# A change to a kernel

A Trainium2 kernel in Tile for eight cores. Each change is traced through the code before it is run; then its result is given, and at the end why.

## The reference

~~~python
import numpy as np
import jax
import jax.numpy as jnp
def _softmax(x, axis=-1):
    return jax.nn.softmax(x, axis=axis)
def _gelu(x):
    return jax.nn.gelu(x, approximate=True)
def _silu(x):
    return jax.nn.silu(x)
def _sigmoid(x):
    return jax.nn.sigmoid(x)
def _layernorm(x, axis=-1, eps=1e-05):
    m = jnp.mean(x, axis=axis, keepdims=True)
    v = jnp.var(x, axis=axis, keepdims=True)
    return (x - m) / jnp.sqrt(v + eps)
def _scatter_add(tgt, idx, src, axis=0):
    return tgt.at[idx].add(src)
def _segment_sum(src, seg, n):
    return jax.ops.segment_sum(src, seg, n)
kernel_name = 'mk_pixart_resid_d1_seqx_r8_b65e8d'
def setup_float32(seed: int=0):
    np.random.seed(seed)
    _w = jnp.asarray
    def _rec_inputs():
        import jax
        import jax.numpy as jnp
        _rk = jax.random.key(0)
        x = 7.22e-05 + 1 * jax.random.normal(jax.random.fold_in(_rk, 1), (4, 512, 128), jnp.float32)
        _lenS = 512 - jax.random.randint(jax.random.fold_in(_rk, 7), (4,), 0, max(1, 512 // 4) + 1, jnp.int32)
        _lenS2 = 77 - jax.random.randint(jax.random.fold_in(_rk, 8), (4,), 0, max(1, 77 // 4) + 1, jnp.int32)
        _ctx_1024P = jax.random.normal(jax.random.fold_in(_rk, 11), (4, 16, 128), jnp.float32)
        _ctx_1024c = jax.random.dirichlet(jax.random.fold_in(_rk, 511), 0.3 * jnp.ones((16,), jnp.float32), (4, 77))
        _ctx_1024t = jnp.einsum('bsk,bkd->bsd', _ctx_1024c, _ctx_1024P)
        _ctx_1024t = _ctx_1024t * jax.lax.rsqrt(jnp.mean(jnp.square(_ctx_1024t)) + 1e-12) * 0.953939
        ctx_1024 = 4.13588e-05 + 0.999923 * (_ctx_1024t + 0.3 * jax.random.normal(jax.random.fold_in(_rk, 611), (4, 77, 128), jnp.float32))
        condB_tau = jax.random.uniform(jax.random.fold_in(_rk, 12), (4,), jnp.float32, 0.0, 1.45372)
        fside_BxS2_0 = 0.0088954 + 1.00633 * jax.random.normal(jax.random.fold_in(_rk, 13), (4, 77), jnp.float32)
        return (x, ctx_1024, condB_tau, fside_BxS2_0)
    x, ctx_1024, condB_tau, fside_BxS2_0 = _rec_inputs()
    def _L0_xcond_setup():
        import jax, jax.numpy as jnp
        import numpy as np
        D_MODEL = 128
        N_HEADS = 16
        key = jax.random.key(0)
        ks = jax.random.split(key, 16)
        B, L, S, D = (4, 256, 256, D_MODEL)
        inp = {'q': jax.random.normal(ks[0], (B, L, D), jnp.float32), 'k': jax.random.normal(ks[1], (B, S, D), jnp.float32), 'v': jax.random.normal(ks[2], (B, S, D), jnp.float32), 'tau': jax.random.uniform(ks[3], (B, 1), jnp.float32, 0.5, 1.5), 'delta': jax.random.normal(ks[4], (B, S), jnp.float32)}
        s = 1.0 / np.sqrt(D)
        inp['Wq'] = jax.random.normal(ks[5], (D, D), jnp.float32) * s
        inp['bq'] = jnp.zeros((D,), jnp.float32)
        inp['Wk'] = jax.random.normal(ks[6], (D, D), jnp.float32) * s
        inp['bk'] = jnp.zeros((D,), jnp.float32)
        inp['Wv'] = jax.random.normal(ks[7], (D, D), jnp.float32) * s
        inp['bv'] = jnp.zeros((D,), jnp.float32)
        inp['Wo'] = jax.random.normal(ks[8], (D, D), jnp.float32) * s
        inp['bo'] = jnp.zeros((D,), jnp.float32)
        return inp
    _L0_xcond_all = _L0_xcond_setup()
    _L0_xcond_in = {k: v for k, v in _L0_xcond_all.items() if k in ('Wq', 'bq', 'Wk', 'bk', 'Wv', 'bv', 'Wo', 'bo')}
    del _L0_xcond_all
    def _L0_ffn_setup():
        import jax, jax.numpy as jnp
        import numpy as np
        N_HEADS = 4
        key = jax.random.key(0)
        k1, k2, k3, k4 = jax.random.split(key, 4)
        dmodel, n_experts, expert_size = (128, 64, 128)
        B, S = (4, 256)
        x = jax.random.normal(k1, (B, S, dmodel), dtype=jnp.float32)
        expert_sel = jax.random.normal(k2, (n_experts, dmodel), dtype=jnp.float32) * dmodel ** (-0.5)
        keys = jax.random.normal(k3, (n_experts, dmodel, expert_size), dtype=jnp.float32) * dmodel ** (-0.5)
        values = jax.random.normal(k4, (n_experts, expert_size, dmodel), dtype=jnp.float32) * (n_experts * expert_size) ** (-0.5)
        return {'x': x, 'expert_sel': expert_sel, 'keys': keys, 'values': values}
    _L0_ffn_all = _L0_ffn_setup()
    _L0_ffn_in = {k: v for k, v in _L0_ffn_all.items() if k in ('expert_sel', 'keys', 'values')}
    del _L0_ffn_all
    return {'x': x, 'ctx_1024': ctx_1024, 'condB_tau': condB_tau, 'fside_BxS2_0': fside_BxS2_0, 'L0_xcond_Wq': _L0_xcond_in['Wq'], 'L0_xcond_bq': _L0_xcond_in['bq'], 'L0_xcond_Wk': _L0_xcond_in['Wk'], 'L0_xcond_bk': _L0_xcond_in['bk'], 'L0_xcond_Wv': _L0_xcond_in['Wv'], 'L0_xcond_bv': _L0_xcond_in['bv'], 'L0_xcond_Wo': _L0_xcond_in['Wo'], 'L0_xcond_bo': _L0_xcond_in['bo'], 'L0_ffn_expert_sel': _L0_ffn_in['expert_sel'], 'L0_ffn_keys': _L0_ffn_in['keys'], 'L0_ffn_values': _L0_ffn_in['values']}
def reference_float32(x, ctx_1024, condB_tau, fside_BxS2_0, L0_xcond_Wq, L0_xcond_bq, L0_xcond_Wk, L0_xcond_bk, L0_xcond_Wv, L0_xcond_bv, L0_xcond_Wo, L0_xcond_bo, L0_ffn_expert_sel, L0_ffn_keys, L0_ffn_values):
    import jax
    import jax.numpy as jnp
    def _L0_xcond_ref(q, k, v, tau, delta, Wq, bq, Wk, bk, Wv, bv, Wo, bo):
        import jax, jax.numpy as jnp
        import numpy as np
        D_MODEL = 128
        N_HEADS = 16
        B, L, D = q.shape
        S = k.shape[1]
        H = N_HEADS
        E = D // H
        qh = (q @ Wq.T + bq).reshape(B, L, H, E)
        kh = (k @ Wk.T + bk).reshape(B, S, H, E)
        vh = (v @ Wv.T + bv).reshape(B, S, H, E)
        scale = 1.0 / np.sqrt(E).astype(np.float32)
        scores = jnp.einsum('blhe,bshe->bhls', qh, kh)
        scores = scores * tau[:, None, None, :] + delta[:, None, None, :]
        a = jax.nn.softmax(scale * scores, axis=-1)
        out = jnp.einsum('bhls,bshd->blhd', a, vh).reshape(B, L, D)
        return out @ Wo.T + bo
    def _L0_ffn_ref(x, expert_sel, keys, values):
        import jax, jax.numpy as jnp
        import numpy as np
        N_HEADS = 4
        B, S, d = x.shape
        n_experts = keys.shape[0]
        xf = x.reshape(-1, d)
        N = xf.shape[0]
        logits = xf @ expert_sel.T
        sel = jax.nn.sigmoid(logits)
        sel_val, sel_idx = jax.lax.top_k(sel, N_HEADS)
        gates = jnp.zeros((N, n_experts), dtype=x.dtype)
        gates = gates.at[jnp.arange(N)[:, None], sel_idx].set(sel_val)
        h = jnp.einsum('nd,kde->nke', xf, keys)
        scores = jax.nn.relu(h) * gates[:, :, None]
        out = jnp.einsum('nke,kev->nv', scores, values)
        return out.reshape(B, S, -1)
    x = x + _L0_xcond_ref(_layernorm(x, axis=-1), ctx_1024, ctx_1024, condB_tau[:, None], fside_BxS2_0, L0_xcond_Wq, L0_xcond_bq, L0_xcond_Wk, L0_xcond_bk, L0_xcond_Wv, L0_xcond_bv, L0_xcond_Wo, L0_xcond_bo)
    x = x + _L0_ffn_ref(_layernorm(x, axis=-1), L0_ffn_expert_sel, L0_ffn_keys, L0_ffn_values)
    return x
_drawn_inputs = setup_float32
def setup_float32(seed=0):
    import zlib
    import numpy as np
    out = dict(_drawn_inputs(seed))
    spreads = {'L0_xcond_bq': (0.0, 0.283),
     'L0_xcond_bk': (0.0, 0.8),
     'L0_xcond_bv': (0.0, 0.1),
     'L0_xcond_bo': (0.0, 0.1)}
    factors = {}
    for name, (base, spread) in spreads.items():
        noise = np.random.default_rng([zlib.crc32(name.encode()), seed]).standard_normal(out[name].shape)
        drawn = base * np.exp(spread * noise) if base else spread * noise
        out[name] = jnp.asarray(drawn.astype(out[name].dtype))
    for name, factor in factors.items():
        out[name] = (out[name] * factor).astype(out[name].dtype)
    return out
def setup_inputs():
    return {k: jnp.asarray(v).astype(jnp.bfloat16) for k, v in setup_float32(0).items()}
def reference(**inputs):
    out = reference_float32(**{k: v.astype(jnp.float32) for k, v in inputs.items()})
    return jax.tree.map(lambda v: v.astype(jnp.bfloat16), out)
~~~

## The kernel

This version passes the check below.

~~~python
import math
import re
from contextlib import ExitStack
import concourse.tile as tile
from concourse import mybir, bass
from concourse.libnrt import PhysicalAddress, get_dma_mask_from_physical, logical_to_physical_core_id
BF = mybir.dt.bfloat16
F32 = mybir.dt.float32
ACT = mybir.ActivationFunctionType
OP = mybir.AluOpType
AX = mybir.AxisListType
BATCH = ("core_a", "core_b")
CORES = ("core_a", "core_b", "hbm")
NQ = 16
H0 = [0, 1, 3, 4, 5]
CR = [128, 128, 128, 128, 104]
SC = 1.0 / math.sqrt(8.0)
NS, NH = 6, 4
ORDER = """
11G 37D 1S 0G 5S 38D 41D 149D 40D 3S 48A 39G 89D 43D 150A 17S 151A 21S 19S f19 63P0 f1 61P1 9G 153D 7S 64D 62A 13G f6
65P2 90A 44D 15S 91A 152D 68P3 92D 154P4 66D 29G 27S 155D 49G 35S 47G 23S f3 71P5 45A 42D 46G 94P1 74P0 95A 75A 72D 67D
156P2 69A 157D 52G 53G 81P4 98P1 158P0 162P0 50G 96P5 25S 159A 55G 85P2 70D 160P1 163D 161D 99A 97A 73A 168P2 166P3
102P0 86A 169D 167D 164P3 103D 31S 100P1 165A 51G 101D 76P2 170P1 77D 172P3 171A 79P0 78D 175P0 108P1 173A 80A 93G 178P3
83P5 106P2 176A 179A 104P2 105A 57G 109D 174P3 177P 107D 180P 110P1 112P1 181D 113A 111D 84D 182D 115P0 183P0 116A 184D
118P3 185P2 119A 33S 187A 114P1 117P 87P 88G 186A 120P 189P3 121D 192A 122D 190P5 193A 195A 196A 194D 277P2 278D 301P1
297P0 123P0 325P3 124D 197A 321P2 298A 198D 125P3 82D 131P 199D 127A 200P2 326A 305P0 129P1 132A 322A 293P3 302D 201D
126D 220P1 202S 130P0 306D 134D 191P 133A 294A 236P2 204G 221D 317P0 212P3 135A 329P1 138D 237A 136A 213A 318D 205G
256P2 59G 330D 273P0 137A 139D 248P3 309P1 257A 140P4 274A 249D 281P2 310A 285P0 286N 289P3 282A 290A 141D 244P1 275D
276P 228P2 142S 279D 280P 229A 232P3 283D 284P 287D 291D 288P 264P0 245A 303D 233A 295D 292P 299D 208P2 296P 268P1 265A
209N 216P3 206G 307D 260P0 269A 300P 144G 304P 224P1 311D 214D 217N 225A 210D 211P 145G 313P2 146G 218D 222D 215P 207G
319D 308P 314A 333P3 219P 147G 223P 261A 312P 234D 226D 240P1 315D 227P 238D 316P 320P 331D 252P2 323D 230D 324P 241A
253N 231P 148G 235P 327D 328P 239P 242D 246D 250D 334A 254D 243P 247P 266G 332P 251P 258D 262D 335D 255P 259P 263P 336P
270D 267P 271P 337D 272D
"""
def input_shard_spec():
    return {
        "x": (BATCH, "hbm", None),
        "ctx_1024": (BATCH, None, None),
        "condB_tau": (BATCH,),
        "fside_BxS2_0": (BATCH, None),
        "L0_ffn_keys": (CORES, None, None),
        "L0_ffn_values": (CORES, None, None),
    }
class Op:
    def __init__(self, name, eng, fn, deps, lat, take, free, part, bank):
        self.name, self.eng, self.fn, self.lat, self.take, self.free, self.part, self.bank = name, eng, fn, lat, take, free, part, bank
        self.deps = [d for d in deps if d is not None]
def kernel(tc, ins, outs):
    nc = tc.nc
    out = outs[0]
    V, A, P, PL = nc.vector, nc.scalar, nc.tensor, nc.gpsimd
    ops = []
    def add(name, eng, dur, fn, deps=(), lat=None, take=None, free=None, part=None, ps=None):
        if isinstance(eng, dict):
            g = fn
        else:
            eng = {eng: dur}
            g = (lambda on: fn()) if fn else None
        bank = [b for b in [free if any(e != "NONE" for e in eng) else None, *(ps if isinstance(ps, list) else [ps])] if b]
        op = Op(name, eng, g, deps, lat, take, free, part, bank)
        op.index = len(ops)
        ops.append(op)
        return op
    with tc.sbuf_pool(name="sb", bufs=1) as sb, tc.psum_pool(name="psum", bufs=1) as psum, ExitStack() as stack:
        T = {}
        SLOT = [0]
        hb = [psum.tile([128, 512], F32, name=f"hb{i}") for i in range(4)]
        sm = [psum.tile([128, 512], F32, name=f"sm{i}") for i in range(3)]
        acc = psum.tile([128, 512], F32, name="acc")
        def hbank(name):
            T[name] = hb[SLOT[0]]
            return T[name]
        def sbank(name, dt=F32):
            k = SLOT[0]
            p = sm[k % 3][:, (k // 3) * 256:(k // 3 + 1) * 256]
            T[name] = p if dt == F32 else p.bitcast(dt)
            return T[name]
        def row(ap):
            return ap.rearrange("(a b) -> a b", a=1)
        xs = sb.tile([128, 2, 128], BF, name="xs")
        ctx = sb.tile([77, 128], BF, name="ctx")
        wraw = {n: sb.tile([128, 128], BF, name="w" + n) for n in "qkvo"}
        sel = sb.tile([64, 128], BF, name="sel")
        bor = sb.tile([1, 256], BF, name="bor")
        boc = sb.tile([128, 1], BF, name="boc")
        colt = sb.tile([64, 1], F32, name="colt")
        colk = sb.tile([64, 2], F32, name="colk")
        colq = sb.tile([64, 2], F32, name="colq")
        colv = sb.tile([128, 1], F32, name="colv")
        colo = sb.tile([128, 1], F32, name="colo")
        KA = sb.tile([73, 1256], BF, name="KA")
        mk = [sb.tile([128, 4, 128], BF, name=f"mk{h}") for h in range(2)]
        mvl = [sb.tile([128, 4, 128], BF, name=f"mvl{h}") for h in range(2)]
        kch = [sb.tile([128, 8, 4, 128], BF, name=f"kc{h}") for h in range(2)]
        vch = [sb.tile([128, 8, 4, 128], BF, name=f"vc{h}") for h in range(2)]
        ident = sb.tile([128, 128], BF, name="ident")
        cmat = sb.tile([128, 128], BF, name="cmat")
        psel = sb.tile([64, 2, 2, 8, 4], BF, name="psel")
        eps = sb.tile([128, 1], F32, name="eps")
        ones = sb.tile([128, 128], BF, name="ones")
        warm = sb.tile([128, 256], BF, name="warm")
        mask8 = sb.tile([64, 8], BF, name="mask8")
        hm = sb.tile([128, 5, 3], BF, name="hm")
        ctxF = sb.tile([128, 640], BF, name="ctxF")
        mask = sb.tile([64, 8, 77], BF, name="mask")
        VA = sb.tile([128, 2, 5, 3, 9], BF, name="VA")
        QA = sb.tile([73, 2, 2, 128], BF, name="QA")
        NM = sb.tile([128, 2, 2, 73], BF, name="NM")
        gath = sb.tile([128, 2, 8, 128], BF, name="gath")
        mv = sb.tile([128, 2, 2], F32, name="mv")
        rstd = sb.tile([128, 2], F32, name="rstd")
        xc = [sb.tile([128, 128], BF, name=f"xc{j}") for j in range(2)]
        xn = [sb.tile([128, 128], BF, name=f"xn{j}") for j in range(2)]
        st = sb.tile([128, 2, 6], F32, name="st")
        ctxT = sb.tile([128, 77], BF, name="ctxT")
        wT = {n: sb.tile([128, 128], BF, name="wT" + n) for n in "qkvo"}
        woC = sb.tile([128, 128], BF, name="woC")
        selT = sb.tile([128, 128], BF, name="selT")
        xnT = [sb.tile([128, 128], BF, name=f"xnT{j}") for j in range(2)]
        kb = [sb.tile([64, 77], BF, name=f"kb{g}") for g in range(2)]
        xcT = [sb.tile([128, 128], BF, name=f"xcT{j}") for j in range(2)]
        grow = [sb.tile([1, 64 * 128], BF, name=f"grow{j}") for j in range(2)]
        R = [[sb.tile([128, 512], BF, name=f"R{j}_{q}") for q in range(NQ)] for j in range(2)]
        osb = [sb.tile([128, 128], BF, name=f"osb{j}") for j in range(2)]
        def evac(name, dst, src, deps, n=128, bias=None, **kw):
            def f(on):
                d, s_ = dst(), src()
                if on == "ACT":
                    A.copy(d, s_) if bias is None else A.activation(d, s_, ACT.Identity, bias=bias)
                elif bias is None:
                    V.tensor_copy(d, s_)
                else:
                    V.tensor_scalar(d, s_, bias, None, OP.add)
            ta, td = 0.052 + n / 1200, n / 960
            if bias is not None:
                ta, td = ta + 0.09, td + 0.06
            return add(name, {"ACT": ta, "DVE": td}, None, f, deps, **kw)
        def ld(name, dst, src, dur=0.01, eng="SP"):
            e = {"SP": nc.sync, "POOL": PL}[eng]
            o = add("i_" + name, eng, 0.38 if eng == "SP" else 0.5, lambda: e.dma_start(out=dst, in_=src), lat=1.0)
            return add("l_" + name, "DMAQ", dur, None, [o])
        def transp(name, src, deps, n=128, m=128):
            def f():
                p = sbank(name, BF)
                P.transpose(p[0:m, 0:n], src, ident[0:n, 0:n])
            return add(name, "PE", 0.066, f, deps + [c_id], take="s")
        def f():
            PL.memset(eps[:], 1e-5)
            PL.memset(ident[:], 0.0)
            PL.affine_select(out=ident[:], in_=ident[:], compare_op=OP.not_equal, fill=1.0, base=0, pattern=[[-1, 128]],
                             channel_multiplier=1)
        c_id = add("c_id", "POOL", 0.75, f)
        l_x = ld("x", xs[:], ins["x"][0].rearrange("(p j) d -> p j d", j=2), 0.182)
        l_ctx = ld("ctx", ctx[:], ins["ctx_1024"][0], 0.11)
        l_wk = ld("wk", wraw["k"][:], ins["L0_xcond_Wk"][:], 0.182)
        l_wq = ld("wq", wraw["q"][:], ins["L0_xcond_Wq"][:], 0.182)
        l_bk = ld("bk", colk[:], ins["L0_xcond_bk"][:].rearrange("(g p) -> p g", g=2), eng="POOL")
        l_tau = ld("tau", colt[:], ins["condB_tau"][:].partition_broadcast(64), eng="POOL")
        l_bq = ld("bq", colq[:], ins["L0_xcond_bq"][:].rearrange("(g p) -> p g", g=2), eng="POOL")
        l_dl = ld("dl", KA[72:73, 0:1232].rearrange("a (h s) -> a h s", s=77),
                  ins["fside_BxS2_0"][:].unsqueeze(1).to_broadcast([1, 16, 77]))
        def ldw(name, dst, src, h):
            return ld(name, dst[:], ins[src][h * 4:h * 4 + 4].rearrange("k d e -> d k e"), 0.728)
        l_mk = [ldw("mk0", mk[0], "L0_ffn_keys", 0)]
        l_wv = ld("wv", wraw["v"][:], ins["L0_xcond_Wv"][:], 0.182)
        l_wo = ld("wo", wraw["o"][:], ins["L0_xcond_Wo"][:], 0.182)
        l_mk.append(ldw("mk1", mk[1], "L0_ffn_keys", 1))
        l_mv = [ldw("mv0", mvl[0], "L0_ffn_values", 0)]
        l_sel = ld("sel", sel[:], ins["L0_ffn_expert_sel"][:], 0.1)
        l_bv = ld("bv", colv[:], ins["L0_xcond_bv"][:].rearrange("(p a) -> p a", a=1), eng="POOL")
        l_boc = ld("boc", boc[:], ins["L0_xcond_bo"][:].rearrange("(p a) -> p a", a=1))
        l_bor = ld("bor", bor[:].rearrange("a (r d) -> a r d", r=2), row(ins["L0_xcond_bo"][:]).unsqueeze(1).to_broadcast([1, 2, 128]))
        l_mv.append(ldw("mv1", mvl[1], "L0_ffn_values", 1))
        add("c_warm", "DVE", 0.3, lambda: V.memset(warm[:], 0.5))
        c_gath = add("c_gath", "DVE", 1.3, lambda: V.memset(gath[:], 0.0))
        c_ones = add("c_ones", "POOL", 0.14, lambda: PL.memset(ones[:], 1.0))
        def f():
            with nc.allow_low_precision("a sum of zeros and one one"):
                V.tensor_reduce(mask8[:], ident[0:64, 0:64].rearrange("p (h i) -> p h i", i=8), AX.X, OP.add)
        c_m8 = add("c_m8", "DVE", 0.15, f, [c_id])
        c_qa = add("c_qa", "DVE", 0.35, lambda: V.tensor_copy(
            QA[64:73, :, :, :].rearrange("r j g t -> r (j g t)"), ident[64:73, 72:73].to_broadcast([9, 512])), [c_id])
        c_cm = add("c_cm", "DVE", 0.12, lambda: V.tensor_scalar(cmat[:], ident[:], -1.0 / 128, None, OP.add), [c_id])
        c_pad = add("c_pad", "DVE", 0.06, lambda: V.memset(KA[:, 1232:1256], 0.0))
        c_cp = add("c_cp", "DVE", 0.06, lambda: V.memset(ctxF[:, 616:640], 0.0))
        c_mask = add("c_mask", "ACT", 0.7, lambda: A.activation(
            mask[:], mask8[:].unsqueeze(2).to_broadcast([64, 8, 77]), ACT.Identity, scale=colt[:]), [c_m8, l_tau])
        def f():
            cm = tc.collective(replica_groups=[list(range(8))],
                               shared_outs=[kch[0][:], kch[1][:], vch[0][:], vch[1][:], gath[:]], sems=6)
            T["cc"] = stack.enter_context(cm)
        w_in = add("w_in", "POOL", 1.0, f, [c_gath], lat=0.0)
        c_hot = []
        for g in range(2):
            def f(on, g=g):
                e = {"POOL": PL.tensor_copy, "DVE": V.tensor_copy, "ACT": A.copy}[on]
                e(KA[64:72, g * 616:(g + 1) * 616].rearrange("r (h s) -> r h s", s=77),
                  ident[64:72, 64:72].unsqueeze(2).to_broadcast([8, 8, 77]))
            c_hot.append(add(f"c_hot{g}", {"POOL": 0.68, "DVE": 0.42, "ACT": 0.65}, None, f, [c_id]))
        def f():
            PL.memset(NM[:], 0.0)
            PL.memset(NM[:, :, :, 72:73], 1.0)
        c_nm = add("c_nm", "POOL", 0.45, f)
        def f():
            PL.memset(hm[:], 1.0)
            for c in range(5):
                o_ = 128 * c - 77 * H0[c]
                PL.affine_select(out=hm[:, c, :], in_=hm[:, c, :], pattern=[[-77, 3]], compare_op=OP.is_ge, fill=0.0,
                                 base=o_, channel_multiplier=1)
                PL.affine_select(out=hm[:, c, :], in_=hm[:, c, :], pattern=[[77, 3]], compare_op=OP.is_ge, fill=0.0,
                                 base=76 - o_, channel_multiplier=-1)
        c_hm = add("c_hm", "POOL", 2.0, f)
        def f():
            for g in range(2):
                PL.tensor_copy(VA[:, g, :, :, 8:9], hm[:].unsqueeze(3))
        c_va = add("c_va", "POOL", 0.35, f, [c_hm])
        def f():
            perm = ident[0:64, 0:64].rearrange("k (r h i) -> k h r i", r=8, h=2)
            PL.tensor_copy(psel[:, 0, :, :, :], perm)
            PL.tensor_scalar(psel[:, 1, :, :, :], perm, -1.0, None, OP.mult)
        c_ps = add("c_ps", "POOL", 0.35, f, [c_id])
        def bc(i, dst, src):
            cc = T["cc"]
            n = cc.remote_dma_broadcast_einops(dst[:], src[:], remote_sem=cc.sems[i], repeat="R p k f -> S p R k f")
            cc.wait_inc(cc.sems[i], n, acquire=[dst[:]])
        w_rdy = []
        for i, (dst_, src_, l) in enumerate([(kch[0], mk[0], l_mk[0]), (kch[1], mk[1], l_mk[1]), (vch[0], mvl[0], l_mv[0]),
                                             (vch[1], mvl[1], l_mv[1])]):
            o = add(f"i_w{i}", "POOL", 0.06, lambda i=i, dst_=dst_, src_=src_: bc(i, dst_, src_), [l, w_in, l_bv], lat=0.37)
            w_rdy.append(add(f"w{i}", "DMAQ", 2.913, None, [o], lat=0.9))
        w_k, w_v = w_rdy[0:2], w_rdy[2:4]
        o = transp("tctx", ctx[:], [l_ctx], n=77)
        o_ctxT = evac("ctxT", lambda: ctxT[:], lambda: T["tctx"][:, 0:77], [o], n=77, free=o)
        o = transp("twk", wraw["k"][:], [l_wk])
        o_wkT = evac("wkT", lambda: wT["k"][:], lambda: T["twk"][:, 0:128], [o], free=o)
        o_ka = []
        for g in range(2):
            def f(g=g):
                p = sbank(f"kT{g}")
                P.matmul(p[0:64, 0:77], wT["k"][:, g * 64:(g + 1) * 64], ctxT[:], start=True, stop=True)
            o = add(f"kT{g}", "PE", 0.09, f, [o_wkT, o_ctxT], take="s")
            o = evac(f"kb{g}", lambda g=g: kb[g][:], lambda g=g: T[f"kT{g}"][0:64, 0:77], [o, l_bk], n=77, bias=colk[:, g:g + 1], free=o)
            o_ka.append(add(f"KA{g}", "DVE", 0.39, lambda g=g: V.tensor_tensor(
                KA[0:64, g * 616:(g + 1) * 616].rearrange("r (h s) -> r h s", s=77), kb[g][:].unsqueeze(1).to_broadcast([64, 8, 77]),
                mask[:], OP.mult), [o, c_mask]))
        o = transp("twq", wraw["q"][:], [l_wq])
        o_wq = evac("wqT", lambda: wT["q"][:], lambda: T["twq"][:, 0:128], [o], free=o)
        def f(on):
            (A.copy if on == "ACT" else V.tensor_copy)(
                ctxF[:, 0:616].rearrange("d (h s) -> d h s", s=77), ctxT[:].unsqueeze(1).to_broadcast([128, 8, 77]))
        o_ctxF = add("ctxF", {"ACT": 0.62, "DVE": 0.42}, None, f, [o_ctxT, c_cp])
        o = transp("twv", wraw["v"][:], [l_wv])
        o = evac("wvT", lambda: wT["v"][:], lambda: T["twv"][:, 0:128], [o], free=o)
        def f():
            p = hbank("vp")
            for g in range(2):
                for c in range(5):
                    P.matmul(p[:, (g * 5 + c) * 24:(g * 5 + c + 1) * 24], ctxF[:, c * 128:(c + 1) * 128],
                             wT["v"][:, g * 64 + H0[c] * 8:g * 64 + H0[c] * 8 + 24], start=True, stop=True)
        o_vp = add("vp", "PE", 0.26, f, [o, o_ctxF], take="h")
        o_va = []
        for g in range(2):
            o_va.append(add(f"VA{g}", "DVE", 0.22, lambda g=g: V.tensor_tensor(
                VA[:, g, :, :, 0:8], T["vp"][:, g * 120:(g + 1) * 120].rearrange("p (c i e) -> p c i e", c=5, i=3),
                hm[:].unsqueeze(3).to_broadcast([128, 5, 3, 8]), OP.mult), [o_vp, c_hm, c_va] + o_va, free=o_vp if g else None, ps=o_vp))
        def f():
            p = sbank("tw")
            P.matmul(p[:, 0:128], wraw["o"][:], cmat[:], start=True, stop=True)
        o = add("twoC", "PE", 0.07, f, [l_wo, c_cm], take="s")
        o_woC = evac("woC", lambda: woC[:], lambda: T["tw"][:, 0:128], [o], free=o)
        o = transp("two", wraw["o"][:], [l_wo])
        o_wo = evac("woT", lambda: wT["o"][:], lambda: T["two"][:, 0:128], [o], free=o)
        def f():
            p = sbank("tbo")
            P.matmul(p[:, 0:1], cmat[:], boc[:], start=True, stop=True)
        o = add("tbo", "PE", 0.07, f, [l_boc, c_cm], take="s")
        o_colo = evac("colo", lambda: colo[:], lambda: T["tbo"][:, 0:1], [o], n=1, free=o)
        def f():
            p = sbank("tsel")
            P.matmul(p[:, 0:128], sel[:], psel[:].rearrange("k a h r i -> k (a h r i)"), start=True, stop=True)
        o = add("tsel", "PE", 0.12, f, [l_sel, c_ps], take="s")
        o_sel = evac("selT", lambda: selT[:], lambda: T["tsel"][:, 0:128], [o], free=o)
        o_acc = add("acc0", "PE", 0.2, lambda: P.matmul(acc[:, 0:256], ones[0:1, :], bor[:], start=True, stop=False, skip_group_check=True),
                    [l_bor, c_ones], ps="acc")
        libt = sb.tile([128, 128], BF, name="libt")
        c_lib = add("lib", "POOL", 4.2, lambda: PL.partition_broadcast(libt[:], ones[0:1, :], channels=128), [c_ones])
        o_xcT, o_G, G = [], [[], []], [[], []]
        o_av_free = None
        for j in range(2):
            def f(j=j):
                V.bn_stats(st[:, j, :], xs[:, j, :])
                V.bn_aggr(mv[:, j, :], st[:, j, :])
            o = add(f"stats{j}", "DVE", 0.4, f, [l_x], lat=0.17)
            o_st = o
            o = add(f"ln{j}", "ACT", 0.19, lambda j=j: A.activation(rstd[:, j:j + 1], mv[:, j, 1:2], ACT.Ln, bias=eps[:]), [o, c_id], lat=0.14)
            o = add(f"rstd{j}", "ACT", 0.1, lambda j=j: A.activation(rstd[:, j:j + 1], rstd[:, j:j + 1], ACT.Exp, scale=-0.5), [o], lat=0.15)
            o = add(f"xn{j}", "DVE", 0.225, lambda j=j: V.tensor_scalar(
                xn[j][:], xs[:, j, :], mv[:, j, 0:1], rstd[:, j:j + 1], OP.subtract, OP.mult), [o])
            o_xc = add(f"xc{j}", {"DVE": 0.165, "POOL": 0.57}, None, lambda on, j=j: {"DVE": V, "POOL": PL}[on].tensor_scalar(
                xc[j][:], xs[:, j, :], mv[:, j, 0:1], None, OP.subtract), [o_st])
            o = transp(f"tx{j}", xn[j][:], [o])
            o_xnT = evac(f"xnT{j}", lambda j=j: xnT[j][:], lambda j=j: T[f"tx{j}"][:, 0:128], [o], free=o)
            o_q, o_nm = [], []
            for g in range(2):
                def f(j=j, g=g):
                    p = sbank(f"qp{j}{g}")
                    P.matmul(p[0:64, 0:128], wT["q"][:, g * 64:(g + 1) * 64], xnT[j][:], start=True, stop=True)
                o = add(f"q{j}{g}", "PE", 0.11, f, [o_xnT, o_wq], take="s")
                o_q.append(evac(f"QA{j}{g}", lambda j=j, g=g: QA[0:64, j, g, :], lambda j=j, g=g: T[f"qp{j}{g}"][0:64, 0:128],
                                [o, l_bq], bias=colq[:, g:g + 1], free=o))
            for g in range(2):
                o_red = []
                for b in range(2):
                    def f(j=j, b=b, g=g):
                        s1 = hbank(f"s1_{j}{g}{b}")
                        P.matmul(s1[:, 0:308], QA[:, j, g, :], KA[:, g * 616 + b * 308:g * 616 + (b + 1) * 308], start=True, stop=True)
                    o = add(f"s1_{j}{g}{b}", "PE", 0.158, f, [o_q[g], o_ka[g], l_dl, c_hot[g], c_qa], take="h")
                    def f(j=j, b=b, g=g):
                        V.tensor_reduce(NM[:, j, g, 64 + b * 4:68 + b * 4], T[f"s1_{j}{g}{b}"][:, 0:308].rearrange("t (h s) -> t h s", s=77),
                                        AX.X, OP.max, negate=True)
                    o_red.append(add(f"red{j}{g}{b}", "DVE", 0.385, f, [o, c_nm], free=o))
                o = transp(f"nmT{j}{g}", NM[:, j, g, :], o_red, m=73)
                o_nm.append(evac(f"nm{j}{g}", lambda j=j, g=g: QA[64:73, j, g, :], lambda j=j, g=g: T[f"nmT{j}{g}"][64:73, 0:128], [o], free=o))
            PT = sb.tile([128, 10, 128], BF, name=f"PT{j}")
            o_av = []
            for b, (c0, c1) in enumerate([(0, 4), (4, 8), (8, 10)]):
                def f(j=j, b=b, c0=c0, c1=c1):
                    s2 = hbank(f"s2_{j}{b}")
                    for c in range(c0, c1):
                        k0 = (c // 5) * 616 + (c % 5) * 128
                        P.matmul(s2[:, (c - c0) * 128:(c - c0 + 1) * 128], KA[:, k0:k0 + 128], QA[:, j, c // 5, :], start=True, stop=True)
                n = (c1 - c0) * 128
                o = add(f"s2_{j}{b}", "PE", 0.067 * (c1 - c0), f, [o_nm[c0 // 5], o_nm[(c1 - 1) // 5], c_pad] + o_ka, take="h")
                o = add(f"exp{j}{b}", "ACT", 0.052 + n / 1200, lambda j=j, b=b, PT=PT, c0=c0, c1=c1, n=n: A.activation(
                    PT[:, c0:c1, :].rearrange("s h t -> s (h t)"), T[f"s2_{j}{b}"][:, 0:n], ACT.Exp, scale=SC), [o], free=o)
                def f(j=j, b=b, PT=PT, c0=c0, c1=c1):
                    if b == 0:
                        sbank(f"av{j}")
                    for c in range(c0, c1):
                        h0 = (c // 5) * 8 + H0[c % 5]
                        P.matmul(T[f"av{j}"][:, h0 * 9:(h0 + 3) * 9], PT[0:CR[c % 5], c, :],
                                 VA[0:CR[c % 5], c // 5, c % 5, :, :].rearrange("p i e -> p (i e)"),
                                 start=(c == 0), stop=(c == 9), skip_group_check=True)
                o_av.append(add(f"av{j}{b}", "PE", 0.026 * (c1 - c0), f, [o] + o_va + o_av, take="s" if b == 0 else None, ps=o_av[0] if b else None,
                                lat=0.05 if b < 2 else None))
            rc = sb.tile([128, 16], F32, name=f"rc{j}")
            at = sb.tile([128, 16, 8], BF, name=f"at{j}")
            def avv(j=j):
                return T[f"av{j}"][:, 0:144].rearrange("t (h e) -> t h e", e=9)
            o = add(f"rc{j}", "DVE", 0.17, lambda rc=rc, avv=avv: V.reciprocal(rc[:], avv()[:, :, 8]), o_av, ps=o_av[0])
            o = add(f"at{j}", "DVE", 0.205, lambda rc=rc, at=at, avv=avv: V.tensor_tensor(
                at[:], avv()[:, :, 0:8], rc[:].unsqueeze(2).to_broadcast([128, 16, 8]), OP.mult), [o], free=o_av[0])
            def f(j=j, at=at):
                p = sbank(f"tat{j}", BF)
                P.transpose(p[:, 0:128], at[:].rearrange("t h e -> t (h e)"), ident[:])
            o = add(f"tat{j}", "PE", 0.07, f, [o, c_id], take="s")
            aT = sb.tile([128, 128], BF, name=f"aT{j}")
            o_aT = evac(f"aT{j}", lambda aT=aT: aT[:], lambda j=j: T[f"tat{j}"][:, 0:128], [o, l_bv], bias=colv[:], free=o)
            def f(j=j, aT=aT):
                p = sbank(f"x2p{j}")
                P.matmul(p[:, 0:128], xc[j][:], ident[:], start=True, stop=False)
                P.matmul(p[:, 0:128], woC[:], aT[:], start=False, stop=True)
            o_x2 = add(f"x2p{j}", "PE", 0.14, f, [o_aT, o_woC, o_xc], take="s")
            o = evac(f"xcT{j}", lambda j=j: xcT[j][:], lambda j=j: T[f"x2p{j}"][:, 0:128], [o_x2, o_colo], bias=colo[:], ps=o_x2)
            o_xcT.append(o)
            sq = sb.tile([128, 128], BF, name=f"sq{j}")
            o_sq = add(f"sq{j}", "ACT", 0.25, lambda j=j, sq=sq: A.activation(sq[:], T[f"x2p{j}"][:, 0:128], ACT.Square, bias=colo[:]),
                       [o_x2], ps=o_x2)
            add(f"x2f{j}", "NONE", 0.0, None, [o, o_sq], lat=0.0, free=o_x2)
            def f(j=j, sq=sq):
                p = sbank(f"sp{j}")
                P.matmul(p[:, 0:1], sq[:], ones[:, 0:1], start=True, stop=True)
            o_sp = add(f"sp{j}", "PE", 0.03, f, [o_sq, c_ones], take="s")
            def f(j=j):
                lp = sbank(f"lp{j}")
                P.matmul(lp[:, 0:128], xcT[j][:], selT[:], start=True, stop=True)
            o_lp = add(f"lp{j}", "PE", 0.07, f, [o_xcT[j], o_sel], take="s")
            def f(j=j, aT=aT):
                P.matmul(acc[:, j * 128:(j + 1) * 128], aT[:], wT["o"][:], start=False, stop=False, skip_group_check=True)
                P.matmul(acc[:, j * 128:(j + 1) * 128], ident[:], xs[:, j, :], start=False, stop=False, skip_group_check=True)
            o_acc = add(f"acc{j + 1}", "PE", 0.14, f, [o_aT, o_wo, o_acc], ps="acc")
            lnv = sb.tile([128, 1], F32, name=f"lnv{j}")
            hln = sb.tile([128, 1], F32, name=f"hln{j}")
            r2 = sb.tile([128, 1], F32, name=f"r2{j}")
            E = sb.tile([128, 64], F32, name=f"E{j}")
            m8 = sb.tile([128, 8], F32, name=f"m8{j}")
            gt = sb.tile([128, 64], BF, name=f"gt{j}")
            gT = sb.tile([64, 128], BF, name=f"gT{j}")
            o = add(f"lnv{j}", "ACT", 0.15, lambda j=j, lnv=lnv: A.activation(lnv[:], T[f"sp{j}"][:, 0:1], ACT.Ln, bias=eps[:], scale=1.0 / 128),
                    [o_sp], free=o_sp, lat=0.15)
            o1 = add(f"r2{j}", "ACT", 0.1, lambda lnv=lnv, r2=r2: A.activation(r2[:], lnv[:], ACT.Exp, scale=-0.5), [o], lat=0.15)
            o2 = add(f"hln{j}", "DVE", 0.07, lambda lnv=lnv, hln=hln: V.tensor_scalar(hln[:], lnv[:], -0.5, None, OP.mult), [o])
            o3 = add(f"E{j}", "ACT", 0.2, lambda j=j, E=E, r2=r2: A.activation(E[:], T[f"lp{j}"][:, 64:128], ACT.Exp, scale=r2[:]),
                     [o1, o_lp], lat=0.15, ps=o_lp)
            o3 = add(f"L{j}", "ACT", 0.15, lambda E=E: A.activation(E[:], E[:], ACT.Ln, bias=1.0), [o3], lat=0.15)
            o3 = add(f"S{j}", "ACT", 0.24, lambda E=E, hln=hln: A.activation(E[:], E[:], ACT.Exp, bias=hln[:], scale=-1.0), [o3, o2])
            om = add(f"m8{j}", "DVE", 0.135, lambda j=j, m8=m8: V.max(m8[:], T[f"lp{j}"][:, 0:64]), [o_lp], ps=o_lp)
            o = add(f"gt{j}", "DVE", 0.2, lambda j=j, gt=gt, m8=m8, E=E: V.scalar_tensor_tensor(
                gt[:], T[f"lp{j}"][:, 0:64], m8[:, 3:4], E[:], OP.is_ge, OP.mult), [o3, om], free=o_lp)
            o = transp(f"tg{j}", gt[:], [o], m=64)
            o = evac(f"gT{j}", lambda gT=gT: gT[:], lambda j=j: T[f"tg{j}"][0:64, 0:128], [o], free=o)
            o = ld(f"grow{j}", grow[j][:].rearrange("a (k t) -> a k t", t=128), gT[:], 0.1)
            ops[-2].deps.append(ops[-3])
            for c, n in enumerate([8, 8, 16, 16, 16] if j == 0 else [16, 16, 16, 16]):
                e0 = len(G[j]) * 4
                t_ = sb.tile([128, n, 128], BF, name=f"G{j}_{c}")
                og = add(f"G{j}{c}", "POOL", 0.374 + n * 0.0625, lambda j=j, e0=e0, n=n, t_=t_: PL.partition_broadcast(
                    t_[:].rearrange("p k t -> p (k t)"), grow[j][:, e0 * 128:(e0 + n) * 128], channels=128), [o, c_lib])
                for i in range(n // 4):
                    o_G[j].append(og)
                    G[j].append(t_[:, i * 4:(i + 1) * 4, :].rearrange("p k t -> p (k t)"))
        PEQ = 0.264
        o_fin = []
        for j in range(2):
            o_last = None
            for q in range(NQ):
                def f(j=j, q=q):
                    h = hbank(f"h{j}_{q}")
                    for i in range(4):
                        P.matmul(h[:, i * 128:(i + 1) * 128], kch[q // 8][:, q % 8, i, :], xcT[j][:], start=True, stop=True)
                o_h = add(f"h{j}_{q}", "PE", PEQ, f, [o_xcT[j], w_k[q // 8]], take="h")
                def f(on, j=j, q=q):
                    if on == "ACT":
                        A.activation(R[j][q][:], T[f"h{j}_{q}"][:], ACT.Relu)
                    elif on == "DVE":
                        V.tensor_scalar(R[j][q][:], T[f"h{j}_{q}"][:], 0.0, None, OP.max)
                    else:
                        T[f"fused{j}_{q}"] = True
                o = add(f"r{j}_{q}", {"ACT": 0.478, "DVE": 0.6, "NONE": 0.0}, None, f, [o_h], free=o_h)
                def f(on, j=j, q=q):
                    if T.get(f"fused{j}_{q}"):
                        V.scalar_tensor_tensor(R[j][q][:], T[f"h{j}_{q}"][:], 0.0, G[j][q], OP.max, OP.mult)
                    else:
                        {"DVE": V, "POOL": PL}[on].tensor_tensor(R[j][q][:], R[j][q][:], G[j][q], OP.mult)
                o = add(f"m{j}_{q}", {"DVE": 0.335, "POOL": 1.11}, None, f, [o, o_G[j][q]], part=o)
                def f(j=j, q=q):
                    for i in range(4):
                        P.matmul(acc[:, j * 128:(j + 1) * 128], R[j][q][:, i * 128:(i + 1) * 128], vch[q // 8][:, q % 8, i, :],
                                 start=False, stop=(q == NQ - 1 and i == 3), skip_group_check=True)
                o_last = add(f"y{j}_{q}", "PE", PEQ, f, [o, w_v[q // 8], o_acc, o_last], lat=0.0 if q < NQ - 1 else None, ps="acc")
            o_fin.append(evac(f"osb{j}", lambda j=j: osb[j][:], lambda j=j: acc[:, j * 128:(j + 1) * 128], [o_last], ps="acc"))
        def dummy(n):
            while n:
                k = min(n, 2)
                P.matmul(acc[:, 256:256 + k * 128], warm[:, 0:128], warm[:, 0:k * 128], start=True, stop=True, skip_group_check=True)
                n -= k
        ENG = {"P": "PE", "A": "ACT", "D": "DVE", "G": "POOL", "S": "SP", "N": "NONE"}
        with tc.manual_schedule():
            A.preload_act_table_set("natural_log_exp_and_others")
            for tok in ORDER.split():
                if tok[0] == "f":
                    dummy(int(tok[1:]))
                else:
                    i, e, k = re.match(r"(\d+)([A-Z])(\d*)", tok).groups()
                    SLOT[0] = int(k or 0)
                    ops[int(i)].fn(ENG[e])
        cc = T["cc"]
        ov = out[:].flatten().rearrange("(r p j d) -> p j r d", r=8, p=128, j=2)
        done = sorted(range(2), key=lambda j: [re.split("[A-Z]", t)[0] for t in ORDER.split()].index(str(o_fin[j].index)))
        for j in done:
            recv = cc.sems[4 + j]
            for arm in tc.SwitchCoreId([mybir.EngineType.Pool], n=512):
                rank = arm.logical % 8
                base = arm.logical - rank
                pd = logical_to_physical_core_id(base, arm.node_id_4, trn_type="TRN2")
                pa = PhysicalAddress.from_phys(pd)
                msk = get_dma_mask_from_physical(arm.pa.phys, pd)
                cc.remote_dma(gath[:, j, rank], osb[j][:], remote_sem=recv, pid=pa.pnc, routing_id=pa.rid, dma_engine_mask=msk)
                if rank == 0:
                    tot = 0
                    for r in range(8):
                        pr = logical_to_physical_core_id(base + r, arm.node_id_4, trn_type="TRN2")
                        tot += get_dma_mask_from_physical(pr, pd).bit_count()
                    cc.wait_inc(recv, tot, acquire=[gath[:, j]])
        for j in done:
            nc.sync.dma_start(out=ov[:, j], in_=gath[:, j])
        stack.close()
~~~

## The check

Each version is built for the chip and then run in the instruction-level simulator with its race detector on. The run must end, and the outputs must be finite and agree with the reference within bounds. A version can fail by a data race, a semaphore race, a deadlock, NaN or inf, wrong values, a read of memory that it has not written, or a refusal by the build. The simulator fills memory that was never written with NaN and refuses most reads of bytes that still belong to an earlier tile. Tile gives a tile its slot at its first write; tiles of one tag take their slots in the order in which the code first writes them, while other ready work may be reordered; a deadlock over slots is found when the kernel is built.

## Change 1, to the kernel above

~~~diff
--- before.py
+++ after.py
@@ -17,20 +17,20 @@
 SC = 1.0 / math.sqrt(8.0)
 NS, NH = 6, 4
 ORDER = """
-11G 37D 1S 0G 5S 38D 41D 149D 40D 3S 48A 39G 89D 43D 150A 17S 151A 21S 19S f19 63P0 f1 61P1 9G 153D 7S 64D 62A 13G f6
-65P2 90A 44D 15S 91A 152D 68P3 92D 154P4 66D 29G 27S 155D 49G 35S 47G 23S f3 71P5 45A 42D 46G 94P1 74P0 95A 75A 72D 67D
-156P2 69A 157D 52G 53G 81P4 98P1 158P0 162P0 50G 96P5 25S 159A 55G 85P2 70D 160P1 163D 161D 99A 97A 73A 168P2 166P3
-102P0 86A 169D 167D 164P3 103D 31S 100P1 165A 51G 101D 76P2 170P1 77D 172P3 171A 79P0 78D 175P0 108P1 173A 80A 93G 178P3
-83P5 106P2 176A 179A 104P2 105A 57G 109D 174P3 177P 107D 180P 110P1 112P1 181D 113A 111D 84D 182D 115P0 183P0 116A 184D
-118P3 185P2 119A 33S 187A 114P1 117P 87P 88G 186A 120P 189P3 121D 192A 122D 190P5 193A 195A 196A 194D 277P2 278D 301P1
-297P0 123P0 325P3 124D 197A 321P2 298A 198D 125P3 82D 131P 199D 127A 200P2 326A 305P0 129P1 132A 322A 293P3 302D 201D
-126D 220P1 202S 130P0 306D 134D 191P 133A 294A 236P2 204G 221D 317P0 212P3 135A 329P1 138D 237A 136A 213A 318D 205G
-256P2 59G 330D 273P0 137A 139D 248P3 309P1 257A 140P4 274A 249D 281P2 310A 285P0 286N 289P3 282A 290A 141D 244P1 275D
-276P 228P2 142S 279D 280P 229A 232P3 283D 284P 287D 291D 288P 264P0 245A 303D 233A 295D 292P 299D 208P2 296P 268P1 265A
-209N 216P3 206G 307D 260P0 269A 300P 144G 304P 224P1 311D 214D 217N 225A 210D 211P 145G 313P2 146G 218D 222D 215P 207G
-319D 308P 314A 333P3 219P 147G 223P 261A 312P 234D 226D 240P1 315D 227P 238D 316P 320P 331D 252P2 323D 230D 324P 241A
-253N 231P 148G 235P 327D 328P 239P 242D 246D 250D 334A 254D 243P 247P 266G 332P 251P 258D 262D 335D 255P 259P 263P 336P
-270D 267P 271P 337D 272D
+37D 1S 43D 0G 3S 44D 38D 5S 7S 41D 19S 9G 11G 15S f18 61P0 40D 149D 89D 62D f3 63P1 48A 21S 31S 13G 47A 23S 150A 151A
+90A 42D 46G f2 71P2 64D 27S 152D 72D 25S 91A f1 65P3 92D 154P4 68P0 155D 74P5 45A 94P2 69D 95D 70D f1 158P1 52G 66A 93G
+159A 49G 33S f1 156P2 67D f1 166P0 83P4 157A 79P0 167D 75A 81P3 29G 17S 96P1 160P1 73A 82A 162P2 97A 84A 168P3 161D f1
+76P0 98P2 99A 50G 51G 85P3 80A 163D f1 164P1 169D 165D 100P1 102P2 101D 170P5 171A 172P3 173A 103D f1 175P1 77D 86D
+104P4 106P2 78D f1 178P3 f1 108P0 53G 174P2 176A 107D 179A 55G 177P 105D f1 180P 109D 181D 112P1 110P0 57G 39G 182D f3
+183P1 184D 111A 115P2 113A 87P 118P3 153G 185P5 116A 187A 114P3 f4 189P4 186D 117P 119A f1 120P 121D 192A 193A 190P2
+273P0 194D 122D 277P1 278D 195A 281P2 285P3 123P0 274A 196A 124D f1 289P0 198D 197A f1 125P1 282A 126A 293P1 199D 200P3
+286D f1 208P2 127A 129P4 212P3 201D 131P 202S 290D 130P0 209D 294A 132A 297P1 35S 216P0 191P 213A 133A 135A 220P3 224P2
+134D 298A 217D f1 301P0 88G 136A 225A 228P1 138D 204G 221D 137A 302D f1 232P2 229A 305P3 139D 306D 236P0 233A 140P2 205G
+237A 309P1 310A 141D 313P2 275D 317P3 279D 283D 240P0 314A 276P 244P1 287D 280P 245A 142S 291D 295D 284P 241A 321P2 299D
+59G 318N 206G 144G 288P 248P1 303D 322A 307D 292P 311D 249A 325P0 210D 296P 326A 252P2 300P 214D 329P1 145G 315D 146G
+253A 333P0 304P 256P2 218D 330A 211P 260P1 215P 308P 319D 257A 334A 207G 312P 222D 219P 226D 230D 223P 264P2 227P 261A
+234D 231P 316P 238D 268P3 320P 235P 323D 324P 327D 265A 331D 335D 147G 328P 239P 242D 332P 148G 246D 243P 250D 254D 336P
+269A 247P 251P 258D 255P 262D 259P 266D 263P 270D 267P 271P 272D 337D
 """
 def input_shard_spec():
     return {
@@ -223,10 +223,10 @@
             cc = T["cc"]
             n = cc.remote_dma_broadcast_einops(dst[:], src[:], remote_sem=cc.sems[i], repeat="R p k f -> S p R k f")
             cc.wait_inc(cc.sems[i], n, acquire=[dst[:]])
-        w_rdy = []
+        w_rdy, o = [], None
         for i, (dst_, src_, l) in enumerate([(kch[0], mk[0], l_mk[0]), (kch[1], mk[1], l_mk[1]), (vch[0], mvl[0], l_mv[0]),
                                              (vch[1], mvl[1], l_mv[1])]):
-            o = add(f"i_w{i}", "POOL", 0.06, lambda i=i, dst_=dst_, src_=src_: bc(i, dst_, src_), [l, w_in, l_bv], lat=0.37)
+            o = add(f"i_w{i}", "POOL", 0.06, lambda i=i, dst_=dst_, src_=src_: bc(i, dst_, src_), [l, w_in, l_bv, o], lat=0.37)
             w_rdy.append(add(f"w{i}", "DMAQ", 2.913, None, [o], lat=0.9))
         w_k, w_v = w_rdy[0:2], w_rdy[2:4]
         o = transp("tctx", ctx[:], [l_ctx], n=77)
@@ -405,20 +405,20 @@
                 e0 = len(G[j]) * 4
                 t_ = sb.tile([128, n, 128], BF, name=f"G{j}_{c}")
                 og = add(f"G{j}{c}", "POOL", 0.374 + n * 0.0625, lambda j=j, e0=e0, n=n, t_=t_: PL.partition_broadcast(
-                    t_[:].rearrange("p k t -> p (k t)"), grow[j][:, e0 * 128:(e0 + n) * 128], channels=128), [o, c_lib])
+                    t_[:].rearrange("p k t -> p (k t)"), grow[j][:, e0 * 128:(e0 + n) * 128], channels=128), [o, c_lib] + o_G[j][-1:])
                 for i in range(n // 4):
                     o_G[j].append(og)
                     G[j].append(t_[:, i * 4:(i + 1) * 4, :].rearrange("p k t -> p (k t)"))
         PEQ = 0.264
         o_fin = []
         for j in range(2):
-            o_last = None
+            o_last = o_m = o_h = None
             for q in range(NQ):
                 def f(j=j, q=q):
                     h = hbank(f"h{j}_{q}")
                     for i in range(4):
                         P.matmul(h[:, i * 128:(i + 1) * 128], kch[q // 8][:, q % 8, i, :], xcT[j][:], start=True, stop=True)
-                o_h = add(f"h{j}_{q}", "PE", PEQ, f, [o_xcT[j], w_k[q // 8]], take="h")
+                o_h = add(f"h{j}_{q}", "PE", PEQ, f, [o_xcT[j], w_k[q // 8], o_h], take="h")
                 def f(on, j=j, q=q):
                     if on == "ACT":
                         A.activation(R[j][q][:], T[f"h{j}_{q}"][:], ACT.Relu)
@@ -427,12 +427,13 @@
                     else:
                         T[f"fused{j}_{q}"] = True
                 o = add(f"r{j}_{q}", {"ACT": 0.478, "DVE": 0.6, "NONE": 0.0}, None, f, [o_h], free=o_h)
-                def f(on, j=j, q=q):
+                def f(j=j, q=q):
                     if T.get(f"fused{j}_{q}"):
                         V.scalar_tensor_tensor(R[j][q][:], T[f"h{j}_{q}"][:], 0.0, G[j][q], OP.max, OP.mult)
                     else:
-                        {"DVE": V, "POOL": PL}[on].tensor_tensor(R[j][q][:], R[j][q][:], G[j][q], OP.mult)
-                o = add(f"m{j}_{q}", {"DVE": 0.335, "POOL": 1.11}, None, f, [o, o_G[j][q]], part=o)
+                        V.tensor_tensor(R[j][q][:], R[j][q][:], G[j][q], OP.mult)
+                o = add(f"m{j}_{q}", "DVE", 0.335, f, [o, o_G[j][q], o_m], lat=0.16, part=o)
+                o_m = o
                 def f(j=j, q=q):
                     for i in range(4):
                         P.matmul(acc[:, j * 128:(j + 1) * 128], R[j][q][:, i * 128:(i + 1) * 128], vch[q // 8][:, q % 8, i, :],
@@ -442,7 +443,8 @@
         def dummy(n):
             while n:
                 k = min(n, 2)
-                P.matmul(acc[:, 256:256 + k * 128], warm[:, 0:128], warm[:, 0:k * 128], start=True, stop=True, skip_group_check=True)
+                P.matmul(acc[:, 256:256 + k * 128], warm[:, 0:128], warm[:, 0:k * 128], start="warm" not in T, stop=False, skip_group_check=True)
+                T["warm"] = True
                 n -= k
         ENG = {"P": "PE", "A": "ACT", "D": "DVE", "G": "POOL", "S": "SP", "N": "NONE"}
         with tc.manual_schedule():
~~~

### Trace

1. The hunks, in order.
- `ORDER` is replaced. It fixes the emission order, the engine and the slot for all `hb` and `sm` banks, with `f` tokens for dummy matmuls.
- The `i_w` loop starts with `o = None` and adds `o` to the deps.
- `G` ops get `o_G[j][-1:]` as a dep.
- `o_m` and `o_h` start as None; `h` ops chain on `o_h`.
- `m` ops become DVE only, with `f(j, q)`, and chain on `o_m`.
- `dummy` uses `start="warm" not in T, stop=False` on `acc[:, 256:512]`.

2. Do the dep edits run? `Op` keeps `[d for d in deps if d is not None]`, so None entries vanish, and `o_G[j][-1:]` is an empty list at first. Emission calls only `ops[int(i)].fn(ENG[e])`, so deps affect no instruction. The index numbering is unchanged because no `add` was added or removed.

3. Does the new `m` signature work? `add` with a string engine makes `g = (lambda on: fn())`, and `f(j=j, q=q)` needs no argument. Every `m` token in the new order (210D to 270D in steps of 4, 275D to 335D) is D. Only 318N sets a fused flag, for `h1_11`. That case closes.

4. The op indices come from counting the `add` calls: 0 `c_id`, 37 `c_warm`, 46 `w_in`, 53/55/57/59 `i_w`, 61 `tctx`, 76 `vp`, 87 `acc0`, 88 `lib`, 89 `stats0`, 149 `stats1`, 208+4q `h0_q`, 272 `osb0`, 273+4q `h1_q`, 337 `osb1`. The final tokens agree.

5. Are early constants written before their first read?
- 37D precedes f18, and 0G precedes 41D, 61P0 and 40D.
- 43D and 44D pad KA and ctxF before 178P3 and 76P0.
- 11G and 40D precede 45A; 9G precedes 69D and 66A; 13G precedes 159A.
- 42D and 31S precede 83P4. 52G and 27S precede 85P3.
- 49G precedes 167D. 50G and 51G precede 77D.
- 39G moved late but still precedes 87P, 189P4 and 88G. 33S precedes 87P.
- 38D precedes 46G, which precedes 53G.

All are in order, and Tile draws the waits from the traced accesses.

6. Is an `sm` slot retaken before its last reader is emitted?
- Slot 0: 61, read 62; 68, read 69; 79, read 80; 110, read 111; 123, read 124; 130, read 135, 138, 139.
- Slot 1: 63/64, 158/159, 96/97, 164/165, 183/184, 125 with 126 and 127.
- Slot 2: 71/72, 94/95, 156/157, 98/99, 174 until 182, 190 until 199, 140/141.
- Slot 3: 65/66, 81/82, 85/86, 114 until 122, 200/201.
- Slot 4: 154/155, 83/84, 104/105, 189/192, 129/132.
- Slot 5: 74/75, 170/171, 185 with 187 and 186.

In the token string each pair ends before the next take. For example, 80A stands before 110P0, and 182D stands before 190P2.

7. Could another `start=True` clear an open `av` group? The Trainium skill's PSUM page says that a first matmul clears the bits of the whole bank in its quadrants, and neighbouring chunks share heads, so a cleared bit would lose a sum. `av1` is in slot 2 (bank sm2, shared with slot 5). Between 174P2 and 180P the PE tokens are 177P and f1, so sm2 is untouched. `av0` is in slot 3 (sm0, with slot 0). Between 114P3 and 120P come f4, 189P4 (slot 4, bank sm1), 117P and f1. Neither group is cut.

8. `hb` banks, first trips.
- hb0: 166 read 167; 76 read 77 and 78; 108 read 109; 273 read 274; 289 read 290.
- hb1: 160/161, 100/101, 175/176, 112/113, 277/278, 293/294.
- hb2: 162/163, 102/103, 106/107, 115/116, 281/282, 208/209.
- hb3: 168/169, 172/173, 178/179, 118/119, 285/286, 212/213.

Each reader precedes the next take.

9. `hb` banks, middle and last trips.
- hb0: 216/217, 301/302, 236/237, 240/241, 325/326, 333/334.
- hb1: 297/298, 228/229, 309/310, 244/245, 248/249, 329/330, 260/261.
- hb2: 224/225, 232/233, 313/314, 321/322, 252/253, 256/257, 264/265.
- hb3: 220/221, 305/306, then 317P3, whose reader is the fused 319D because 318N leaves the bank held, then 268/269.

268P3 stands after 319D, so the held bank is safe.

10. Do gates and weights arrive in time? For j=1, 204G precedes 275D to 287D, 205G precedes 291D to 303D, 206G precedes 307D to 319D, and 207G precedes 323D. For j=0, 144G covers q 0-1 before 210D, 145G precedes 218D, 146G precedes 226D, 147G precedes 242D and 148G precedes 258D. 53G precedes 273P0, 55G precedes 305P3, 57G precedes 276P, and 59G precedes 308P, the first vch[1] reader.

11. Does the late 35S make a cycle? On SP it stands after 202S, which needs 201D and 200P3. The PE work before 200P3 needs only w0, issued at 53G. 59G, needing 35S, comes later on Pool than 53G, 55G and 57G. 205G needs only 202S. No chain leads from 35S back to 59G, on one core or across cores.

12. Dummies and `acc`. Could warm matmuls spoil the accumulation, given that f4 and six f1 follow 87P? The first chunk of f18 has start=True over 256:512 and sets T["warm"]; every later one has start=False. 87P then clears the whole bank's bits and writes 0:256. Later dummies write only columns 256:512: f4's first chunk overwrites both halves, and the rest add 32 per trip, which stays finite. Nothing reads those columns. Bits of columns 0:256 survive until 336P and 271P, since no start=True reaches `acc` after 87P. With the earlier start=True form these placements would have cleared them, so the dummy hunk is what matches the order.

13. QA rows. `nm` copies overwrite QA[64:73] after the s1 matmuls of that (j, g): 165D after 160 and 162, 171A after 166 and 168, 105D after 100 and 102, 111A after 106 and 108. Each s2 follows the `nm` it needs: 172P3 after 165D, 175P1 after 171A, 112P1 after 105D, 115P2 after 111A.

14. The tail. 272D precedes 337D, so `done` is [0, 1]; each uses its own sem, 4+j. 337D follows 336P and 272D follows 271P.

15. Weighing. No read precedes its writer, no slot is retaken early, and no queue cycle was found. The riskiest new access is a warm matmul on the `acc` bank after 87P, and `start="warm" not in T` closes it. The forecast is a pass, with the remaining doubt in how the builder takes dummies that never stop, though `skip_group_check=True` is on them.

Verdict before the run: it passes the check (chance of passing: 91 in 100).

### Result

The version passed the check.

## Why change 1 passed

A near version gave wrong values:

~~~text
AssertionError: relative error 9.907495e-01 > 2e-2
assert 0.9907495327660228 < 0.02
~~~

From that version to this one:

~~~diff
--- before.py
+++ after.py
@@ -444,5 +444,6 @@
             while n:
                 k = min(n, 2)
-                P.matmul(acc[:, 256:256 + k * 128], warm[:, 0:128], warm[:, 0:k * 128], start=True, stop=True, skip_group_check=True)
+                P.matmul(acc[:, 256:256 + k * 128], warm[:, 0:128], warm[:, 0:k * 128], start="warm" not in T, stop=False, skip_group_check=True)
+                T["warm"] = True
                 n -= k
         ENG = {"P": "PE", "A": "ACT", "D": "DVE", "G": "POOL", "S": "SP", "N": "NONE"}
~~~

The place most likely to break is the `acc` bank after `87P`. That op clears the bank and writes the bias to columns 0:256 with `stop=False`. The new `ORDER` then places f4 and six f1 dummies behind it, on columns 256:512 of the same bank; the old `ORDER` has every f token before `87P`.

The rule comes from the skill's PSUM page: a first matmul clears the written bits of the whole 2 KiB bank in its quadrants, not only its own columns, and the next matmul without it overwrites.

The near version differs only in the dummy: `start=True`. There, f4 makes the bias lost at `131P` and `191P`. The last two f1, after `217D` and `302D`, follow both of those ops and precede the first y matmul, `276P`. So the first y of each half overwrites the attention term and the residual `xs`; only the expert sum remains. That fits the finite error of 0.99 against 2e-2; the message itself names no line.

Here `start="warm" not in T` is true only for the first chunk of f18, before `87P`. Later dummies write only columns that nothing reads, and the `acc` bits stay set up to `271P` and `336P`.

The added deps order nothing at emission: the loop calls only `fn`, in `ORDER`.

On a chip. No chip run of this version is shown, and a pass in the simulator leaves that open.

The trace in hindsight. Step 12 decided it and named the true mechanism. Its counts hold: f4 and six f1 follow `87P`, the f1 after `119A`, `124D`, `197A`, `286D`, `217D` and `302D`. The first dummy token is f18, whose two-wide first chunk covers 256:512 before `87P`. The result settles step 15's doubt over "dummies that never stop": the build and the simulator accept them. The near version's run confirms the closing sentence of step 12. The trace did not single out the two f1 after `191P`, which cost the most.

To carry over. When a reordering moves warm-up matmuls behind the opening of an accumulation in the same PSUM bank, check each one's start flag, because it clears the written bits of the whole bank in its quadrants even on disjoint columns.
